# A change to a kernel

A Trainium2 kernel in raw Bass. Each change is traced through the code before it is run; then its result is given, and at the end why.

## The inputs

From the reference program:

~~~python
kernel_name = 'mk_prb_d1_jaxref_r4_0d889c'
_drawn_inputs = setup_inputs
def setup_inputs(seed: int=0):
    np.random.seed(seed)
    _w = jnp.asarray
    def _L0_attn_setup():
        import jax, jax.numpy as jnp
        import numpy as np
        B, S, E, H = (2, 512, 512, 16)
        NOPE, ROPE, VD = (128, 64, 128)
        QH = NOPE + ROPE
        LORA = 128
        ROPE_THETA = 10000.0
        EPS = 1e-06
        def _rope(xp, cos, sin):
            d2 = xp.shape[-1] // 2
            x1, x2 = (xp[..., :d2], xp[..., d2:])
            return jnp.concatenate([x1 * cos - x2 * sin, x2 * cos + x1 * sin], axis=-1)
        key = jax.random.key(seed)
        ks = jax.random.split(key, 5)
        sd = lambda n: 1.0 / np.sqrt(n)
        return {'x': jax.random.normal(ks[0], (B, S, E), jnp.float32), 'wq': jax.random.normal(ks[1], (E, H * QH), jnp.float32) * sd(E), 'wkv_a': jax.random.normal(ks[2], (E, LORA + ROPE), jnp.float32) * sd(E), 'wkv_b': jax.random.normal(ks[3], (LORA, H * (NOPE + VD)), jnp.float32) * sd(LORA), 'wo': jax.random.normal(ks[4], (H * VD, E), jnp.float32) * sd(H * VD), 'kv_norm_scale': jnp.ones((LORA,), jnp.float32)}
    _L0_attn_in = _L0_attn_setup()
    def _L0_ffn_setup():
        import math
        import jax, jax.numpy as jnp
        import numpy as np
        DIM = 512
        RANK = 8
        B, T = (4, 1024)
        def _orthogonal(key, n):
            a = jax.random.normal(key, (n, n), dtype=jnp.float32)
            q, r = jnp.linalg.qr(a)
            q = q * jnp.sign(jnp.diagonal(r))[None, :]
            return q
        key = jax.random.key(seed)
        kx, kf = jax.random.split(key)
        x = jax.random.normal(kx, (B, T, DIM), dtype=jnp.float32)
        fkeys = jax.random.split(kf, RANK)
        factors = jnp.stack([_orthogonal(fkeys[r], DIM) * (r + 1) ** (-0.5) for r in range(RANK)])
        bias = jnp.zeros((DIM,), dtype=jnp.float32)
        return {'x': x, 'factors': factors, 'bias': bias}
    _L0_ffn_in = _L0_ffn_setup()
    _d = {'L0_attn_x': _L0_attn_in['x'], 'L0_attn_wq': _L0_attn_in['wq'], 'L0_attn_wkv_a': _L0_attn_in['wkv_a'], 'L0_attn_wkv_b': _L0_attn_in['wkv_b'], 'L0_attn_wo': _L0_attn_in['wo'], 'L0_attn_kv_norm_scale': _L0_attn_in['kv_norm_scale'], 'L0_ffn_factors': _L0_ffn_in['factors'], 'L0_ffn_bias': _L0_ffn_in['bias']}
    _x0 = _d['L0_attn_x']
    _d['L0_attn_x'] = jax.random.normal(jax.random.fold_in(jax.random.key(seed), 1), (1, 2048, 512), dtype=_x0.dtype)
    del _x0
    return _d
def setup_inputs(seed=0):
    import zlib
    import numpy as np
    out = dict(_drawn_inputs(seed))
    spreads = {'L0_attn_kv_norm_scale': (1.0, 0.2), 'L0_ffn_bias': (0.0, 0.1)}
    factors = {}
    for name, (base, spread) in spreads.items():
        noise = np.random.default_rng([zlib.crc32(name.encode()), seed]).standard_normal(out[name].shape)
        drawn = base * np.exp(spread * noise) if base else spread * noise
        out[name] = jnp.asarray(drawn.astype(out[name].dtype))
    for name, factor in factors.items():
        out[name] = (out[name] * factor).astype(out[name].dtype)
    return out
~~~

## The kernel

This version passes the check below. Parts that the changes do not touch are left out, as marked.

~~~python
from contextlib import ExitStack
import numpy as np
import concourse.bass as bass
from concourse import mybir
F32, F32R = mybir.dt.float32, mybir.dt.float32r
F16, BF16 = mybir.dt.float16, mybir.dt.bfloat16
ALU = mybir.AluOpType
ACT = mybir.ActivationFunctionType
AX_X = mybir.AxisListType.X
P = 128
S, E, H = 2048, 512, 16
NOPE, ROPE, VD, LORA, RANK = 128, 64, 128, 128, 8
QH, HALF = NOPE + ROPE, ROPE // 2
CH = 512
NT, NC, KE, QT = S // P, S // CH, E // P, CH // P
NP = NT // 2
# ... lines 17 to 21 left out
NU = NC * H
SBANKS, OB, MB = 4, 4, 5
MBANKS = 3
NEX, NST = 4, 8
def chunk(i):
    return ORDER[i // H]
def pieces(c, r):
    w = [CH] * c + [(r + 1) * P]
    if c and r == 0:
        w[c - 1:] = [CH - P, 2 * P]
    return [(sum(w[:p]), n) for p, n in enumerate(w)]
FIRST = [sum(QT * (chunk(m) + 1) for m in range(i)) for i in range(NU + 1)]
PIECES = FIRST[NU]
def piece(i, r, p):
    return FIRST[i] + r * (chunk(i) + 1) + p
def rows_done(R):
# ... lines 38 to 87 stand in the diff
        if t < NT:
            pre.append(("xt", t))
        if t == 0:
            pre.append(("wabs", 0))
        if t == 2:
            pre += [("tq", 1), ("tkv", 1)]
        if t == 4:
# ... lines 95 to 101 stand in the diff
    ctx = ExitStack()
    with ctx:
        def sb(name, shape, dt):
            return ctx.enter_context(nc.sbuf_tensor(name, shape, dt))
        kTh = sb("kTh", [P, S], F32R)
        kTl = sb("kTl", [P, S], F32R)
        kRh = sb("kRh", [P, S], F32R)
        kRl = sb("kRl", [P, S], F32R)
        vH = sb("vH", [P, NT, LORA], F16)
        vL = sb("vL", [P, NT, LORA], F16)
        xT = sb("xT", [P, 2, KE, CH], F32R)
# ... lines 113 to 116 left out
        wA = sb("wA", [P, 2, 2, E], F32R)
        wP = sb("wP", [P, 2, E], F32R)
        wX = sb("wX", [P, 2, E], F32R)
        wKV = sb("wKV", [P, 2, 2 * P], F32R)
# ... lines 121 to 138 left out
        stats = sb("stats", [P, NT, 6], F32)
        mv = sb("mv", [P, NT, 2], F32)
        rstd = sb("rstd", [P, 3, NT], F32)
        ssq = sb("ssq", [P, 3, NT], F32)
        ps = ctx.enter_context(nc.psum_tensor("ps", [P, 8, CH], F32))
        with ExitStack() as stage_one:
            facs_sb = stage_one.enter_context(nc.sbuf_tensor("facs", [P, 3, E], F32))
            bias_sb = stage_one.enter_context(nc.sbuf_tensor("bias_all", [P, E], F32))
            ropen_sb = stage_one.enter_context(nc.sbuf_tensor("ropen", [P, NT, 2, HALF], F32))
            facbuf, biasb, ropen = [facs_sb[:, n, :] for n in range(3)], bias_sb[:, :], ropen_sb[:, :, :, :]
        wV = sb("wV", [P, 2, 2, E], F32R)
# ... lines 150 to 152 left out
        pT = sb("pT", [P, 2, 2 * NT, CH], F16)
# ... lines 154 to 158 left out
        wa = [q[:, 1, :, :].rearrange("p a n -> p (a n)")[:, i * KE * QH:(i + 1) * KE * QH].rearrange(
            "p (k n) -> p k n", k=KE) for i in range(2)]
        fsum = [ex[:, k4, :] for k4 in range(KE)]
        xn = rot
        kt = [tab[:, i, :].rearrange("p (t n) -> p t n", t=2) for i in range(2)]
        ktmp = junk[:, 2 * P:4 * P].bitcast(F32).rearrange("p (a t n) -> p a t n", a=2, t=2)
        wA_d = nc.dram_tensor("w_abs", [H, P, 2, E], F32).ap()
        wV_d = nc.dram_tensor("w_vo", [H, P, 2, E], F32).ap()
        wP_d = nc.dram_tensor("w_pe", [H // 2, P, 2, E], F32).ap()
        xT_d = nc.dram_tensor("x_t", [NC - 1, P, 2 * KE, CH], F32).ap()
        acc_d = nc.dram_tensor("x_ffn", [2, P, QT, E], F32).ap()
# ... lines 170 to 179 stand in the diff
            "d_ropen", "d_f0", "d_f1", "d_f2", "d_xTs", "d_accs0", "d_accs1", "d_acc", "d_xT", "d_out",
            "d_sA0", "d_sA1", "d_sV0", "d_sV1", "d_sP", "d_lA0", "d_lA1", "d_lV0", "d_lV1", "d_lP"]
        names += [f"d_pT{n}" for n in range(NST)]
        z = {n: ctx.enter_context(nc.semaphore("s_" + n)) for n in names}
        pre_uses, body_uses = bank_order()
        NPRE = len(pre_uses)
        uses = pre_uses + body_uses
        use = {k: n for n, k in enumerate(uses)}
        bank_of = [[MB, MB + 1, MB + 2, OB][n % 4] if n < NPRE else MB + (n - NPRE) % MBANKS
                   for n in range(len(uses))]
        def f(ap):
            return ap.bitcast(F32)
        def bank(key):
            return ps[:, bank_of[use[key]], :]
# ... lines 194 to 212 left out
        def kv_cols(m):
            return slice(0 if m < H else P, 2 * P if m >= 3 else P)
# ... lines 215 to 218 left out
        def _(e):
            def three(o, a, b, first=True, last=True):
                e.matmul(o, a[0], b[0], start=first, stop=False)
                e.matmul(o, a[0], b[1], start=False, stop=False)
                return e.matmul(o, a[1], b[0], start=False, stop=last)
            def count(key):
                return key[1] // 2 + 1 if key[0] == "pe" else key[1] + 1
            def free_bank(key):
                n = use[key]
                before = [m for m in range(max(0, n - 8), n) if bank_of[m] == bank_of[n]]
                if before:
                    e.wait_ge(z["v_" + uses[before[-1]][0]], count(uses[before[-1]]))
                return bank(key)
            def wq_transpose(h):
                b = free_bank(("tq", h))
                e.wait_ge(z["d_wq"], 16 * (h + 1))
                for k4 in range(KE):
                    ins = e.transpose(b[:, k4 * P:(k4 + 1) * P], wsq[:, k4, :], ident[:, :])
                ins.then_inc(z["p_tq"], 1)
            def kv_transpose(m):
                b = free_bank(("tkv", m))
                e.wait_ge(z["v_skv"], m + 1)
                for at in range(kv_cols(m).start, kv_cols(m).stop, P):
                    ins = e.transpose(b[:, at:at + P], wkv[:, at:at + P], ident[:, :])
                ins.then_inc(z["p_tkv"], 1)
            def w_abs(h):
                b = free_bank(("wabs", h))
                e.wait_ge(z["v_tq"], h + 1)
                e.wait_ge(z["v_tkv"], h + 1)
                for k4 in range(KE):
                    cols = slice(k4 * P, (k4 + 1) * P)
                    ins = three(b[:, cols], [wX[:, a, cols] for a in range(2)], [wKV[:, a, 0:P] for a in range(2)])
                ins.then_inc(z["p_wabs"], 1)
            def w_vo(h):
                b = free_bank(("wvo", h))
                e.wait_ge(z["v_wo"], h + 1)
                e.wait_ge(z["v_tkv"], h + 4)
                three(b, [wKV[:, a, P:2 * P] for a in range(2)], [wV[:, h % 2, a, :] for a in range(2)]).then_inc(
                    z["p_wvo"], 1)
            def transpose_x(t):
                b = free_bank(("xt", t))
                e.wait_ge(z["a_xn"], t + 1)
# ... lines 261 to 281 left out
            def ffn(t):
                b = free_bank(("ffn", t))
                if t == 0:
                    e.wait_ge(z["v_ff"], KE)
                for k4 in range(KE):
                    ins = three(b, [x_tile(t, a)[:, k4, :] for a in range(2)], [ff[:, a, k4, :] for a in range(2)],
                                k4 == 0, k4 == KE - 1)
                ins.then_inc(z["p_ffn"], 1)
            def q_latent(i):
                b = free_bank(("q", i))
                if i < H:
                    e.wait_ge(z["v_wabs"], i + 1)
# ... lines 294 to 297 left out
                for k4 in range(KE):
                    ins = three(b, [wA[:, i % 2, a, k4 * P:(k4 + 1) * P] for a in range(2)],
                                [xT[:, a, k4, :] for a in range(2)], k4 == 0, k4 == KE - 1)
                ins.then_inc(z["p_q"], 1)
            def q_rope(i):
                b = free_bank(("pe", i))
                if i < H:
                    e.wait_ge(z["v_wpe"], i // 2 + 1)
                else:
                    e.wait_ge(z["d_lP"], 16 * ((i - H) // 2 + 1))
                for k4 in range(KE):
                    ins = three(b, [wP[:, a, k4 * P:(k4 + 1) * P] for a in range(2)],
                                [xT[:, a, k4, :] for a in range(2)], k4 == 0, k4 == KE - 1)
                ins.then_inc(z["p_pe"], 1)
            def scores(i, r, p):
                n = piece(i, r, p)
                k0, keys = pieces(chunk(i), r)[p]
                b = s_bank(n)[:, 0:keys]
                qs, ks = slice(r * P, (r + 1) * P), slice(k0, k0 + keys)
                if n >= SBANKS:
# ... lines 318 to 324 stand in the diff
                e.matmul(b, q[:, i % 2, 0, qs], kTl[:, ks], start=False, stop=False)
                e.matmul(b, q[:, i % 2, 1, qs], kTh[:, ks], start=False, stop=False)
                if r == 0 and p == 0:
                    e.wait_ge(z["g_parts"], 2 * i + 2)
                e.matmul(b, q[:, i % 2, 2, qs], kRh[:, ks], start=False, stop=False)
                e.matmul(b, q[:, i % 2, 2, qs], kRl[:, ks], start=False, stop=True).then_inc(z["p_s"], 1)
            def values(i, part):
                c = chunk(i)
# ... lines 333 to 338 stand in the diff
                        for p, (k0, keys) in enumerate(pieces(c, r)):
                            if k0 <= j * P < k0 + keys and (j * P == k0 or j == part.start):
                                e.wait_ge(*landed(piece(i, r, p)))
                    ins = three(ps[:, OB, n0:], [vH[:, j, :], vL[:, j, :]],
                                [pT[:, i % 2, 2 * j + a, n0:] for a in range(2)], j == 0, j == tiles - 1)
                if part.stop == tiles:
                    ins.then_inc(z["p_pv"], 1)
            def head_output(n):
                i, t = divmod(n, QT)
                b = free_bank(("out", n))
                e.wait_ge(z["v_o"], i + 1)
                if i < H:
                    e.wait_ge(z["v_wvo"], i + 1)
                else:
                    e.wait_ge(z[f"d_lV{i % 2}"], 16 * ((i - H) // 2 + 1))
                three(b, [oT[:, a, t * P:(t + 1) * P] for a in range(2)],
                      [wV[:, i % 2, a, :] for a in range(2)]).then_inc(z["p_out"], 1)
            def fill(kind, n):
                if kind == "q":
                    q_latent(n)
                elif kind == "pe":
                    q_rope(n)
                elif kind == "pv":
                    values(*n)
                elif kind == "out":
                    head_output(n)
                elif kind == "wvo":
                    w_vo(n)
                elif kind == "tq":
                    wq_transpose(n)
                elif kind == "tkv":
# ... lines 370 to 375 stand in the diff
            for t in range(NT + 4):
                p = t // 2
                if t < NT:
                    transpose_x(t)
                if t == 0:
                    w_abs(0)
                if t == 2:
                    wq_transpose(1)
                    kv_transpose(1)
                if t == 4:
                    w_abs(1)
                if t % 2 == 1 and 0 <= p - 2 < NP:
                    keys(p - 2)
                if 0 <= t - 2 < NT:
# ... lines 390 to 396 stand in the diff
                    if i < NU:
                        for p in range(chunk(i) + 1):
                            scores(i, r, p)
                    for kind, n in fills(i, r):
                        fill(kind, n)
        @block.scalar
        def _(e):
            def normalize(t):
                e.wait_ge(z["v_nmr"], t // 2 + 1)
                if t >= 2:
                    e.wait_ge(z["p_xt"], t - 1)
                e.activation(xn[:, t % 2, :], acc_tile(t), ACT.Identity, bias=rstd[:, 2, t:t + 1],
                             scale=rstd[:, 1, t:t + 1]).then_inc(z["a_xn"], 1)
            def norm_scale(p2):
                ts = slice(2 * p2, 2 * p2 + 2)
                e.wait_ge(z["v_var"], p2 + 1)
                e.activation(rstd[:, 0, ts], mv[:, ts, 1], ACT.Sqrt, bias=eps[:, 0:1]).then_inc(z["a_sd"], 1)
            def latent(p2):
# ... lines 415 to 417 left out
                for i in range(2):
                    n = 2 * p2 + i
                    if n:
                        e.wait_ge(z["a_sq"], n)
                    e.activation(junk[:, 0:LORA], b[:, i, 0:LORA], ACT.Square,
                                 accum_out=ssq[:, 0, n:n + 1]).then_inc(z["a_sq"], 1)
                e.wait_ge(z["a_sq"], 2 * p2 + 2)
                e.activation(ssq[:, 1, ts], ssq[:, 0, ts], ACT.Sqrt, bias=eps[:, 1:2],
                             scale=1.0 / LORA).then_inc(z["a_rms"], 1)
            def value_parts(p2):
                ts = slice(2 * p2, 2 * p2 + 2)
                e.wait_ge(z["v_kk"], p2 + 1)
                e.activation(vH[:, ts, :], kt[p2 % 2][:, :, 0:LORA], ACT.Copy).then_inc(z["a_vH"], 1)
            def keys(p2):
                b = bank(("kT", p2))
                cols = slice(2 * p2 * P, (2 * p2 + 2) * P)
                e.wait_ge(z["p_kT"], p2 + 1)
                e.activation(kTh[:, cols], b[:, 0:2 * P], ACT.Copy)
                e.activation(kRh[:, cols], b[:, 2 * P:4 * P], ACT.Copy).then_inc(z["a_kT"], 1)
# ... lines 437 to 460 stand in the diff
                    e.wait_ge(z["p_pe"], i // 2)
                    e.wait_ge(z["d_sP"], 16 * (i // 2))
                e.activation(by4(wP[:, 0, :]), wsp[:, :, :], ACT.Copy).then_inc(z["a_wpe"], 1)
            def w_o(h):
                e.wait_ge(z["d_wo"], 16 * (h + 1))
                if h >= 2:
# ... lines 467 to 475 stand in the diff
            def rope_parts(i):
                e.wait_ge(z["g_rot"], i // 2 + 1)
                if i >= 2:
                    e.wait_ge(z["p_s"], FIRST[i - 1])
                e.activation(q[:, i % 2, 2, :], rot[:, 0, :], ACT.Copy).then_inc(z["a_parts"], 1)
            def exps(i, r, p):
                n = piece(i, r, p)
                k0, keys = pieces(chunk(i), r)[p]
                if p == 0:
                    e.wait_ge(z["v_nm"], i * QT + r + 1)
                    if r == 0 and i >= 2:
                        e.wait_ge(z["v_den"], i - 1)
                if n >= NEX:
                    e.wait_ge(z["g_pL"], n - NEX + 1)
                e.activation(ex[:, n % NEX, 0:keys], s_bank(n)[:, 0:keys], ACT.Exp,
                             bias=nm[:, (i * QT + r) % 4:(i * QT + r) % 4 + 1], scale=SCALE,
                             accum_out=ssum[:, i % 2, r, p:p + 1]).then_inc(z["a_exp"], 1)
            def high_parts(i, r, p):
                n = piece(i, r, p)
                k0, keys = pieces(chunk(i), r)[p]
                if n >= NST:
                    e.wait_ge(*landed(n - NST))
                elif n == 0:
                    e.wait_ge(z["d_accs0"], 16)
                    e.wait_ge(z["d_accs1"], 16)
                e.wait_ge(z["a_exp"], n + 1)
                e.activation(stage(n, keys)[:, :, 0, :], ex[:, n % NEX, 0:keys].rearrange("p (t n) -> p t n", n=P),
                             ACT.Copy).then_inc(z["a_pH"], 1)
            def read_output(i):
                e.wait_ge(z["p_pv"], i + 1)
                if i:
                    e.wait_ge(z["p_out"], i * QT)
                e.activation(oT[:, 0, :], ps[:, OB, :], ACT.Copy).then_inc(z["a_o"], 1)
            def fill(kind, n):
                if kind == "q":
                    q_latent(n)
                elif kind == "parts":
                    rope_parts(n)
# ... lines 514 to 535 stand in the diff
            norm_scale(1)
            for t in range(NT + 4):
                p = t // 2
                if t + 1 < NT:
                    normalize(t + 1)
                if t < NT:
                    transpose_x(t)
# ... lines 543 to 554 stand in the diff
                    w_pe(0)
                if t % 2 == 1 and 0 <= p - 2 < NP:
                    keys(p - 2)
                if t % 2 == 1 and 0 <= p - 1 < NP:
                    latent(p - 1)
                if t % 2 == 1 and p + 2 < NP:
                    norm_scale(p + 2)
            q_latent(0)
            for k4 in range(KE):
                e.wait_ge(z["g_fac"], NF - 2 * KE + k4 + 1)
                e.activation(ff[:, 0, k4, :], fsum[k4], ACT.Copy).then_inc(z["a_ff"], 1)
            rope_parts(0)
            for i in range(NU + 2):
                for r in range(QT):
                    last = chunk(i) if i < NU else -1
                    for p in range(last + 1):
# ... lines 571 to 576 left out
                    if last >= 0:
                        high_parts(i, r, last)
                    if last < 2 or r >= 2:
# ... lines 580 to 582 left out
        def _(e):
# ... lines 584 to 592 left out
            def norm_scale(p2):
                ts = slice(2 * p2, 2 * p2 + 2)
                e.wait_ge(z["a_sd"], p2 + 1)
                e.reciprocal(rstd[:, 1, ts], rstd[:, 0, ts]).then_inc(z["v_rstd"], 1)
                e.wait_ge(z["v_rstd"], p2 + 1)
                e.scalar_tensor_tensor(out=rstd[:, 2, ts], in0=mv[:, ts, 0], scalar=-1.0, in1=rstd[:, 1, ts],
                                       op0=ALU.mult, op1=ALU.mult).then_inc(z["v_nmr"], 1)
            def scale_kv(m):
                cols = kv_cols(m)
                if m == 0:
                    e.wait_ge(z["d_scl"], 16)
                e.wait_ge(z["d_wkv"], 16 * kv_loads(m))
# ... lines 605 to 621 stand in the diff
                    z["v_wpe"], 1)
            def w_o(h):
                e.wait_ge(z["a_wo"], h + 1)
# ... lines 625 to 633 stand in the diff
                    z["v_xt"], 1)
            def latent(p2):
                b = latent_bank(p2)
                ts = slice(2 * p2, 2 * p2 + 2)
                cos, sin = ropen[:, ts, 0, :], ropen[:, ts, 1, :]
                lo, hi = b[:, :, LORA:LORA + HALF], b[:, :, LORA + HALF:QH]
                kk = kt[p2 % 2]
                twice = kk[:, :, LORA:2 * P].rearrange("p t (a d n) -> p t a d n", a=2, d=2)
                r1, r2 = twice[:, :, 0, 0, :], twice[:, :, 1, 0, :]
                if p2 == 0:
                    e.wait_ge(z["d_ropen"], 16)
                e.wait_ge(z["a_rms"], p2 + 1)
                e.reciprocal(ssq[:, 2, ts], ssq[:, 1, ts]).then_inc(z["v_rr"], 1)
                if p2 >= 2:
                    e.wait_ge(z["p_kT"], p2 - 1)
                    e.wait_ge(z["v_vL"], p2 - 1)
# ... lines 650 to 658 left out
                e.tensor_tensor(r1, r1, ktmp[:, 0, :, :], ALU.subtract)
# ... lines 660 to 664 left out
            def value_parts(p2):
                ts = slice(2 * p2, 2 * p2 + 2)
                e.wait_ge(z["a_vH"], p2 + 1)
                e.tensor_tensor(vL[:, ts, :], kt[p2 % 2][:, :, 0:LORA], vH[:, ts, :], ALU.subtract).then_inc(
                    z["v_vL"], 1)
            def keys(p2):
                b = bank(("kT", p2))
                cols = slice(2 * p2 * P, (2 * p2 + 2) * P)
                e.wait_ge(z["a_kT"], p2 + 1)
                e.tensor_tensor(kTl[:, cols], b[:, 0:2 * P], f(kTh[:, cols]), ALU.subtract)
                e.tensor_tensor(kRl[:, cols], b[:, 2 * P:4 * P], f(kRh[:, cols]), ALU.subtract).then_inc(z["v_kT"], 1)
            def ffn(t):
                e.wait_ge(z["p_ffn"], t + 1)
                e.wait_ge(z["g_bias"], t + 1)
                e.scalar_tensor_tensor(out=acc_tile(t), in0=bank(("ffn", t)), scalar=float(RANK) ** -0.5,
                                       in1=acc_tile(t), op0=ALU.mult, op1=ALU.add).then_inc(z["v_ffn"], 1)
            def q_latent(i):
                e.wait_ge(z["a_q"], i + 1)
                e.tensor_tensor(q[:, i % 2, 1, :], bank(("q", i)), f(q[:, i % 2, 0, :]), ALU.subtract).then_inc(
                    z["v_q"], 1)
            def q_rope(i):
                b = bank(("pe", i))
# ... lines 687 to 693 left out
                e.tensor_tensor(rot[ROPE:P, 1, :], b[0:ROPE, :], tab[ROPE:P, 1, :], ALU.mult).then_inc(z["v_pe"], 1)
            def maxima(i, r, p):
                n = piece(i, r, p)
                c = chunk(i)
# ... lines 698 to 707 left out
            def row_max(i, r):
                c = chunk(i)
                R = i * QT + r
                m = gm[:, R % 4, 0:1]
                e.wait_ge(z["v_max"], piece(i, r, c) + 1)
# ... lines 713 to 716 left out
                if R >= 4:
                    e.wait_ge(z["a_exp"], rows_done(R - 4))
                e.scalar_tensor_tensor(out=nm[:, R % 4:R % 4 + 1], in0=m, scalar=-SCALE, in1=head[:, 0:1],
                                       op0=ALU.mult, op1=ALU.add).then_inc(z["v_nm"], 1)
            def denominators(i):
                c = chunk(i)
                s = ssum[:, i % 2, :, 0:c + 1]
                e.wait_ge(z["a_exp"], FIRST[i + 1])
# ... lines 725 to 727 left out
            def read_output(i):
                e.wait_ge(z["a_o"], i + 1)
                e.tensor_tensor(oT[:, 1, :], ps[:, OB, :], f(oT[:, 0, :]), ALU.subtract).then_inc(z["v_o"], 1)
            def head_output(n):
# ... lines 732 to 740 left out
                e.scalar_tensor_tensor(out=a, in0=bank(("out", n)), scalar=rden[:, i % 2, t:t + 1], in1=a,
                                       op0=ALU.mult, op1=ALU.add).then_inc(z["v_out"], 1)
            def fill(kind, n):
                if kind == "q":
                    q_latent(n)
                elif kind == "pe":
                    q_rope(n)
                elif kind == "pv":
                    if n[1].stop == QT * (chunk(n[0]) + 1):
                        read_output(n[0])
                elif kind == "out":
                    head_output(n)
                elif kind == "den":
                    denominators(n)
                elif kind == "wvo":
                    w_vo(n)
                elif kind == "tq":
                    wq_transpose(n)
                elif kind == "tkv":
# ... lines 760 to 769 stand in the diff
            scale_kv(0)
            wq_transpose(0)
            kv_transpose(0)
            norm_scale(0)
            norm_stats(1)
            norm_scale(1)
            for t in range(NT + 4):
                p = t // 2
                if t % 2 == 0 and 0 <= p - 2 < NP:
                    latent(p - 2)
                if t < NT:
                    transpose_x(t)
                if t == 0:
                    e.wait_ge(z["a_wa"], 1)
                    e.tensor_tensor(wa[1], wa_f, f(wa[0]), ALU.subtract).then_inc(z["v_wa"], 1)
                    w_abs(0)
                    scale_kv(1)
                if t == 2:
                    wq_transpose(1)
                    kv_transpose(1)
                if t == 4:
                    w_abs(1)
                if t % 2 == 0 and 0 <= p - 2 < NP:
                    value_parts(p - 2)
                if t == NT:
                    w_pe(0)
                if t % 2 == 1 and 0 <= p - 2 < NP:
                    keys(p - 2)
                if p + 2 < NP:
                    if t % 2 == 0:
                        norm_stats(p + 2)
                    else:
                        norm_scale(p + 2)
            q_rope(0)
            q_latent(0)
# ... lines 805 to 811 stand in the diff
                    if i < NU:
                        for p in range(chunk(i) + 1):
                            maxima(i, r, p)
                        row_max(i, r)
                    for kind, n in fills(i, r):
                        fill(kind, n)
        @block.gpsimd
        def _(e):
            def factor(i):
                r, k4 = divmod(i, KE)
                if r == 0:
# ... lines 823 to 828 left out
                    e.wait_ge(z["g_fac"], i - 2 * KE + 1)
                e.tensor_tensor(fsum[k4], fsum[k4], facbuf[n], ALU.add).then_inc(z["g_fac"], 1)
            def add_bias(t):
                if t == 0:
                    e.wait_ge(z["d_bias"], 16)
                    e.wait_ge(z["a_xn"], NT)
                e.tensor_tensor(acc_tile(t), acc_tile(t), biasb, ALU.add).then_inc(z["g_bias"], 1)
            def q_rope(i):
                e.wait_ge(z["v_pe"], i // 2 + 1)
                e.tensor_tensor(rot[:, 0, :], rot[:, 0, :], rot[:, 1, :], ALU.add).then_inc(z["g_rot"], 1)
            def rope_parts(i):
                e.wait_ge(z["a_parts"], i + 1)
                if i == 0:
                    e.wait_ge(z["g_rot"], 1)
                elif i % H == 0:
                    e.wait_ge(z["g_pL"], FIRST[i])
                else:
                    e.wait_ge(z["g_pL"], piece(i - 1, 1, chunk(i - 1)) + 1)
                hi = q[:, i % 2, 2, :]
                for half in range(2):
                    src = slice((2 * half + i % 2) * HALF, (2 * half + i % 2 + 1) * HALF)
                    dst = slice((2 * half + 1 - i % 2) * HALF, (2 * half + 2 - i % 2) * HALF)
                    e.tensor_tensor(hi[dst, :], rot[src, 0, :], f(hi[src, :]), ALU.subtract).then_inc(
                        z["g_parts"], 1)
                    e.wait_ge(z["g_parts"], 2 * i + half + 1)
            def low_parts(i, r, p):
                n = piece(i, r, p)
                k0, keys = pieces(chunk(i), r)[p]
                s = stage(n, keys)
                e.wait_ge(z["a_pH"], n + 1)
                e.tensor_tensor(s[:, :, 1, :], ex[:, n % NEX, 0:keys].rearrange("p (t n) -> p t n", n=P),
                                s[:, :, 0, :], ALU.subtract).then_inc(z["g_pL"], 1)
# ... lines 861 to 874 left out
            for t in range(NT):
                add_bias(t)
            for i in range(NU):
                for r in range(QT):
                    for p in range(chunk(i) + 1):
                        low_parts(i, r, p)
                    for kind, n in fills(i, r):
                        if kind == "pe":
                            q_rope(n)
                        elif kind == "parts":
                            rope_parts(n)
        @block.sync
        def _(e):
# ... lines 888 to 896 left out
            def load_wq(h):
                if h:
                    e.wait_ge(z["p_tq"], h)
                e.dma_start(wsq[:, :, :], wqv[:, :, h * QH:h * QH + NOPE]).then_inc(z["d_wq"], 16)
            def load_wkv(m):
                if m:
                    e.wait_ge(z["p_tkv"], m)
# ... lines 904 to 908 left out
            def load_wo(h):
                if h:
                    e.wait_ge(z["v_wo"], h)
                e.dma_start(wso[:, :], wo[h * VD:(h + 1) * VD, :]).then_inc(z["d_wo"], 16)
            def load_wp(i):
                if i:
                    e.wait_ge(z["v_wpe"], i // 2)
# ... lines 916 to 931 left out
            def store_abs(h):
                e.wait_ge(z["v_wabs"], h + 1)
                e.dma_start(wA_d[h], f(wA[:, h % 2, :, :])).then_inc(z[f"d_sA{h % 2}"], 16)
            def store_vo(h):
                e.wait_ge(z["v_wvo"], h + 1)
                e.dma_start(wV_d[h], f(wV[:, h % 2, :, :])).then_inc(z[f"d_sV{h % 2}"], 16)
            def store_pe(i):
                e.wait_ge(z["v_wpe"], i // 2 + 1)
                e.dma_start(wP_d[i // 2], f(wP[:, :, :])).then_inc(z["d_sP"], 16)
            def load_abs(i):
                if i < H + 2:
                    e.wait_ge(z[f"d_sA{i % 2}"], 16 * (H // 2))
                e.wait_ge(z["p_q"], i - 1)
                e.dma_start(f(wA[:, i % 2, :, :]), wA_d[i % H]).then_inc(z[f"d_lA{i % 2}"], 16)
            def load_vo(i):
# ... lines 947 to 949 left out
                e.dma_start(f(wV[:, i % 2, :, :]), wV_d[i % H]).then_inc(z[f"d_lV{i % 2}"], 16)
# ... lines 951 to 961 left out
                    e.dma_start(f(xT[:, a, :, :]), xT_d[ORDER[k], :, a * KE:(a + 1) * KE, :]).then_inc(z["d_xT"], 16)
            def load_residual(k):
                e.wait_ge(z["d_out"], 16 * QT * (k - 1))
                e.dma_start(acc[:, k % 2, :, :], acc_d[ORDER[k]]).then_inc(z["d_acc"], 16)
            def store_output(k, t):
                e.wait_ge(z["v_out"], (k * H + H - 1) * QT + t + 1)
                row = ORDER[k] * CH + t * P
                e.dma_start(out[row:row + P, :], acc[:, k % 2, t, :]).then_inc(z["d_out"], 16)
            def transpose(i, r, p):
                n = piece(i, r, p)
                k0, keys = pieces(chunk(i), r)[p]
# ... lines 973 to 979 stand in the diff
                e.dma_start_transpose(
                    pT[:, i % 2, 2 * (k0 // P):2 * (k0 + keys) // P, r * P:(r + 1) * P],
                    stage(n, keys).rearrange("p t a n -> p (t a n)")).then_inc(landed(n)[0], 16)
            load_x(0)
            load_wq(0)
            e.dma_start(scl[:, :], kvs.rearrange("(p a) -> p a", a=1)).then_inc(z["d_scl"], 16)
            load_wkv(0)
            e.dma_start(wa_f, wkv_a.rearrange("(k p) n -> p k n", p=P)).then_inc(z["d_wa"], 16)
            load_x(1)
            load_x(2)
            facs = iter(range(NF))
            for _, i in zip(range(KE + 3), facs):
# ... lines 992 to 995 left out
            for p in range(3, NP):
# ... lines 997 to 1000 left out
            for t in range(NT):
                for _, i in zip(range(3), facs):
# ... lines 1003 to 1008 left out
            e.wait_ge(z["p_kT"], NP)
            e.wait_ge(z["v_vL"], NP)
# ... lines 1011 to 1015 left out
            for c in range(2):
                e.wait_ge(z["v_ffn"], QT * (c + 1))
                e.dma_start(acc_d[c], acc_st[:, c, :, :]).then_inc(z[f"d_accs{c}"], 16)
            for i in range(NU + 2):
                k, h = divmod(i, H)
                for r in range(QT):
                    if i < NU:
                        for p in range(chunk(i) + 1):
                            transpose(i, r, p)
                    if r == 0:
                        if 1 <= i and i + 1 < H:
                            store_abs(i + 1)
                        if H <= i - 1 < NU:
                            load_vo(i - 1)
                    if r == 1:
                        if H <= i + 3 < NU:
# ... lines 1032 to 1039 left out
                    if r == 2:
# ... lines 1041 to 1046 left out
                        if i % 2 and H <= i + 3 < NU:
                            load_pe(i + 3)
                    if r == 1 and h == H - 3 and k + 1 < NC:
                        e.wait_ge(z["v_pe"], (k + 1) * H // 2)
# ... lines 1051 to 1057 left out
            e.wait_ge(z["d_out"], 16 * NT)
# ... lines 1059 to 1062 left out
def rope_tables():
# ... lines 1064 to 1069 left out
    by_pos = np.stack([cos, sin], 1).reshape(NT, P, 2, HALF).transpose(1, 0, 2, 3)
    return by_row, np.ascontiguousarray(by_pos)
def kernel(L0_attn_x, L0_attn_wq, L0_attn_wkv_a, L0_attn_wkv_b, L0_attn_wo, L0_attn_kv_norm_scale,
# ... lines 1073 to 1076 left out
    arrays = {"x": np.ascontiguousarray(L0_attn_x).reshape(S, E), "wq": L0_attn_wq, "wkv_a": L0_attn_wkv_a,
              "wkv_b": L0_attn_wkv_b, "wo": L0_attn_wo, "kvs": L0_attn_kv_norm_scale,
# ... lines 1079 to 1087 left out
~~~

## The check

Each version is built for the chip and then run in the instruction-level simulator with its race detector on. The run must end, and the outputs must be finite and agree with the reference within bounds. A version can fail by a data race, a semaphore race, a deadlock, NaN or inf, wrong values, a read of memory that it has not written, or a refusal by the build. The simulator fills memory that was never written with NaN and refuses most reads of bytes that still belong to an earlier tile.

## Change 1, to the kernel above

~~~diff
--- before.py
+++ after.py
@@ -38,50 +38,58 @@
     i, r = divmod(R, QT)
     return piece(i, r, chunk(i)) + 1
 def pe_at(e):
-    return (e - 1, 1) if e % H == 0 else (e - 2, 3)
+    return (e - 1, 0) if e % H == 0 else (e - 2, 3)
 def value_tiles(i, r):
     if not 1 <= i <= NU:
         return range(0)
     n = QT * (chunk(i - 1) + 1)
-    cuts = (0, 0, n // 3, 2 * n // 3, n) if i < NU and chunk(i) >= 2 else (0, 0, 0, n // 2, n)
+    c = chunk(i) if i < NU else 0
+    cuts = (0, 0, 0, 0, n) if c == 0 else (0, 0, 0, n // 2, n) if c == 1 else (0, 0, n // 3, 2 * n // 3, n)
     return range(cuts[r], cuts[r + 1])
 def fills(i, r):
     out = []
     if r == 0:
-        if i + 2 <= H + 2:
-            out.append(("skv", i + 2))
         for e in range(2, H, 2):
             if i == max(0, e - 3):
                 out.append(("wpe", e))
+        if 1 <= i <= H:
+            out.append(("wo", i - 1))
         if i + 1 < NU:
             out.append(("q", i + 1))
+        if i + 2 <= H + 2:
+            out.append(("skv", i + 2))
+    if 2 <= i:
+        out.append(("out", (i - 2) * QT + r))
+    if i == 0:
+        out += [("ffn", t) for t in range(NT // 2, NT) if (t - NT // 2 + 1) // 2 == r or (r == 3 and t == NT - 1)]
     if r == 1:
         if 1 <= i <= H:
-            out.append(("wo", i - 1))
+            out.append(("wo_low", i - 1))
+        for e in range(2, H, 2):
+            if i == max(0, e - 3):
+                out.append(("wpe_low", e))
+        if i + 2 < H:
+            out.append(("tq", i + 2))
         if i + 2 <= H + 2:
             out.append(("tkv", i + 2))
         if 1 <= i <= NU:
             out.append(("den", i - 1))
         if i + 1 < NU and (i + 1) % H:
             out.append(("parts", i + 1))
-    if r == 2:
-        if i + 2 < H:
-            out.append(("tq", i + 2))
-        if 1 <= i <= H:
-            out.append(("wvo", i - 1))
-    if r == 3 and i + 2 < H:
-        out.append(("wabs", i + 2))
-    if 2 <= i:
-        out.append(("out", (i - 2) * QT + r))
     for e in range(2, NU, 2):
         if (i, r) == pe_at(e):
             out.append(("pe", e))
-    if r == 3 and i + 1 < NU and (i + 1) % H == 0:
-        out.append(("parts", i + 1))
     if value_tiles(i, r):
         out.append(("pv", (i - 1, value_tiles(i, r))))
+    if r == 2:
+        if 1 <= i <= H:
+            out.append(("wvo", i - 1))
+        if i + 2 < H:
+            out.append(("wabs", i + 2))
+        if i + 1 < NU and (i + 1) % H == 0:
+            out.append(("parts", i + 1))
     return out
-IN_BANKS = ("q", "pe", "tkv", "wvo", "tq", "wabs", "out")
+IN_BANKS = ("q", "pe", "tkv", "wvo", "tq", "wabs", "out", "ffn")
 def bank_order():
     pre = [("tq", 0), ("tkv", 0)]
     for t in range(NT + 4):
@@ -95,7 +103,7 @@
             pre.append(("wabs", 1))
         if t % 2 == 1 and 0 <= t // 2 - 2 < NP:
             pre.append(("kT", t // 2 - 2))
-    pre += [("pe", 0), ("q", 0)] + [("ffn", t) for t in range(NT)]
+    pre += [("pe", 0), ("q", 0)] + [("ffn", t) for t in range(NT // 2)]
     body = [k for i in range(NU + 2) for r in range(QT) for k in fills(i, r) if k[0] in IN_BANKS]
     return pre, body
 def build(nc, x, wq, wkv_a, wkv_b, wo, kvs, factors, bias, rope_t, rope_n, out):
@@ -170,10 +178,10 @@
         names = [
             "p_tq", "p_tkv", "p_wabs", "p_wvo", "p_xt", "p_kva", "p_kT", "p_ffn", "p_pe", "p_q", "p_out",
             "p_s", "p_pv",
-            "a_wa", "a_sd", "a_xn", "a_xt", "a_sq", "a_rms", "a_vH", "a_kT", "a_ff", "a_tq", "a_tkv", "a_wabs",
-            "a_wpe", "a_wo", "a_wvo", "a_q", "a_parts", "a_o", "a_exp", "a_pH",
+            "a_wa", "a_sd", "a_xn", "a_xt", "a_sq", "a_rms", "a_vH", "a_kT", "a_ff",
+            "a_wpe", "a_wo", "a_q", "a_parts", "a_o", "a_exp", "a_pH",
             "v_wa", "v_bn", "v_var", "v_rstd", "v_nmr", "v_xt", "v_rr", "v_kva", "v_rope", "v_kk", "v_vL",
-            "v_kT", "v_ff", "v_skv", "v_tq", "v_tkv", "v_wabs", "v_wpe", "v_wo", "v_wvo", "v_q", "v_pe",
+            "v_kT", "v_ff", "v_skv", "v_tq", "v_tkv", "v_wabs", "v_tq_hi", "v_tkv_hi", "v_wabs_hi", "v_wvo_hi", "v_wpe", "v_wo", "v_wvo", "v_q", "v_pe",
             "v_rm", "v_nm", "v_ffn", "v_ts", "v_den", "v_o", "v_out", "v_max",
             "g_zero", "g_const", "g_fac", "g_bias", "g_rot", "g_parts", "g_pL",
             "d_wq", "d_wo", "d_wp", "d_wkv", "d_scl", "d_tab", "d_x0", "d_x1", "d_w", "d_wa", "d_bias",
@@ -318,7 +326,7 @@
                     e.wait_ge(z["a_exp"], n - SBANKS + 1)
                 elif n == 0:
                     e.wait_ge(z["v_kva"], NP)
-                    e.wait_ge(z["v_ffn"], NT)
+                    e.wait_ge(z["v_kT"], NP)
                 if r == 0 and p == 0:
                     e.wait_ge(z["v_q"], i + 1)
                 e.matmul(b, q[:, i % 2, 0, qs], kTh[:, ks], start=True, stop=False)
@@ -333,6 +341,10 @@
                 tiles = QT * (c + 1)
                 if part.start == 0 and i:
                     e.wait_ge(z["v_o"], i)
+                elif part.start == 0:
+                    last = [k for k, b in zip(pre_uses, bank_of) if b == OB][-1]
+                    e.wait_ge(z["v_" + last[0]], count(last))
+                    e.wait_ge(z["v_vL"], NP)
                 for j in part:
                     n0 = max(0, j - QT * c) * P
                     for r in range(n0 // P, QT):
@@ -370,6 +382,8 @@
                     kv_transpose(n)
                 elif kind == "wabs":
                     w_abs(n)
+                elif kind == "ffn":
+                    ffn(n)
             e.wait_ge(z["g_const"], 1)
             wq_transpose(0)
             kv_transpose(0)
@@ -390,7 +404,7 @@
                     latent_product(t - 2)
             q_rope(0)
             q_latent(0)
-            for t in range(NT):
+            for t in range(NT // 2):
                 ffn(t)
             for i in range(NU + 2):
                 for r in range(QT):
@@ -437,24 +451,6 @@
             def transpose_x(t):
                 e.wait_ge(z["p_xt"], t + 1)
                 e.activation(x_tile(t, 0), by4(bank(("xt", t))), ACT.Copy).then_inc(z["a_xt"], 1)
-            def wq_transpose(h):
-                e.wait_ge(z["p_tq"], h + 1)
-                if h:
-                    e.wait_ge(z["p_wabs"], h)
-                e.activation(wX[:, 0, :], bank(("tq", h)), ACT.Copy).then_inc(z["a_tq"], 1)
-            def kv_transpose(m):
-                cols = kv_cols(m)
-                e.wait_ge(z["p_tkv"], m + 1)
-                if m:
-                    e.wait_ge(z["p_wabs"], min(m, H))
-                if m > 3:
-                    e.wait_ge(z["p_wvo"], m - 3)
-                e.activation(wKV[:, 0, cols], bank(("tkv", m))[:, cols], ACT.Copy).then_inc(z["a_tkv"], 1)
-            def w_abs(h):
-                e.wait_ge(z["p_wabs"], h + 1)
-                if h >= 2:
-                    e.wait_ge(z[f"d_sA{h % 2}"], 16 * (h // 2))
-                e.activation(wA[:, h % 2, 0, :], bank(("wabs", h)), ACT.Copy).then_inc(z["a_wabs"], 1)
             def w_pe(i):
                 e.wait_ge(z["d_wp"], 64 * (i // 2 + 1))
                 if i:
@@ -467,9 +463,6 @@
                     e.wait_ge(z["p_out"], (h - 1) * QT)
                     e.wait_ge(z[f"d_sV{h % 2}"], 16 * (h // 2))
                 e.activation(wV[:, h % 2, 0, :], wso[:, :], ACT.Copy).then_inc(z["a_wo"], 1)
-            def w_vo(h):
-                e.wait_ge(z["p_wvo"], h + 1)
-                e.activation(wV[:, h % 2, 0, :], bank(("wvo", h)), ACT.Copy).then_inc(z["a_wvo"], 1)
             def q_latent(i):
                 e.wait_ge(z["p_q"], i + 1)
                 e.activation(q[:, i % 2, 0, :], bank(("q", i)), ACT.Copy).then_inc(z["a_q"], 1)
@@ -514,22 +507,12 @@
                 elif kind == "pv":
                     if n[1].stop == QT * (chunk(n[0]) + 1):
                         read_output(n[0])
-                elif kind == "wvo":
-                    w_vo(n)
-                elif kind == "tq":
-                    wq_transpose(n)
-                elif kind == "tkv":
-                    kv_transpose(n)
-                elif kind == "wabs":
-                    w_abs(n)
                 elif kind == "wo":
                     w_o(n)
                 elif kind == "wpe":
                     w_pe(n)
             e.wait_ge(z["g_zero"], 1)
             e.activation(ssq[:, 0, 0:1], eps[:, 0:1], ACT.Sqrt, bias=eps[:, 0:1])
-            wq_transpose(0)
-            kv_transpose(0)
             e.wait_ge(z["g_const"], 1)
             norm_scale(0)
             normalize(0)
@@ -543,12 +526,6 @@
                 if t == 0:
                     e.wait_ge(z["d_wa"], 16)
                     e.activation(wa[0], wa_f, ACT.Copy).then_inc(z["a_wa"], 1)
-                    w_abs(0)
-                if t == 2:
-                    wq_transpose(1)
-                    kv_transpose(1)
-                if t == 4:
-                    w_abs(1)
                 if t % 2 == 0 and 0 <= p - 2 < NP:
                     value_parts(p - 2)
                 if t == NT:
@@ -605,17 +582,32 @@
                 e.tensor_tensor(wkv[:, cols], wkv[:, cols], scl[:, 0:1].broadcast_to([P, cols.stop - cols.start]),
                                 ALU.mult).then_inc(z["v_skv"], 1)
             def wq_transpose(h):
-                e.wait_ge(z["a_tq"], h + 1)
-                e.tensor_tensor(wX[:, 1, :], bank(("tq", h)), f(wX[:, 0, :]), ALU.subtract).then_inc(z["v_tq"], 1)
+                b = bank(("tq", h))
+                e.wait_ge(z["p_tq"], h + 1)
+                if h:
+                    e.wait_ge(z["p_wabs"], h)
+                e.tensor_copy(wX[:, 0, :], b).then_inc(z["v_tq_hi"], 1)
+                e.wait_ge(z["v_tq_hi"], h + 1)
+                e.tensor_tensor(wX[:, 1, :], b, f(wX[:, 0, :]), ALU.subtract).then_inc(z["v_tq"], 1)
             def kv_transpose(m):
                 cols = kv_cols(m)
-                e.wait_ge(z["a_tkv"], m + 1)
-                e.tensor_tensor(wKV[:, 1, cols], bank(("tkv", m))[:, cols], f(wKV[:, 0, cols]), ALU.subtract).then_inc(
-                    z["v_tkv"], 1)
+                b = bank(("tkv", m))[:, cols]
+                e.wait_ge(z["p_tkv"], m + 1)
+                if m:
+                    e.wait_ge(z["p_wabs"], min(m, H))
+                if m > 3:
+                    e.wait_ge(z["p_wvo"], m - 3)
+                e.tensor_copy(wKV[:, 0, cols], b).then_inc(z["v_tkv_hi"], 1)
+                e.wait_ge(z["v_tkv_hi"], m + 1)
+                e.tensor_tensor(wKV[:, 1, cols], b, f(wKV[:, 0, cols]), ALU.subtract).then_inc(z["v_tkv"], 1)
             def w_abs(h):
-                e.wait_ge(z["a_wabs"], h + 1)
-                e.tensor_tensor(wA[:, h % 2, 1, :], bank(("wabs", h)), f(wA[:, h % 2, 0, :]), ALU.subtract).then_inc(
-                    z["v_wabs"], 1)
+                b = bank(("wabs", h))
+                e.wait_ge(z["p_wabs"], h + 1)
+                if h >= 2:
+                    e.wait_ge(z[f"d_sA{h % 2}"], 16 * (h // 2))
+                e.tensor_copy(wA[:, h % 2, 0, :], b).then_inc(z["v_wabs_hi"], 1)
+                e.wait_ge(z["v_wabs_hi"], h + 1)
+                e.tensor_tensor(wA[:, h % 2, 1, :], b, f(wA[:, h % 2, 0, :]), ALU.subtract).then_inc(z["v_wabs"], 1)
             def w_pe(i):
                 e.wait_ge(z["a_wpe"], i // 2 + 1)
                 e.tensor_tensor(by4(wP[:, 1, :]), wsp[:, :, :], by4(f(wP[:, 0, :])), ALU.subtract).then_inc(
@@ -625,9 +617,11 @@
                 e.tensor_tensor(wV[:, h % 2, 1, :], wso[:, :], f(wV[:, h % 2, 0, :]), ALU.subtract).then_inc(
                     z["v_wo"], 1)
             def w_vo(h):
-                e.wait_ge(z["a_wvo"], h + 1)
-                e.tensor_tensor(wV[:, h % 2, 1, :], bank(("wvo", h)), f(wV[:, h % 2, 0, :]), ALU.subtract).then_inc(
-                    z["v_wvo"], 1)
+                b = bank(("wvo", h))
+                e.wait_ge(z["p_wvo"], h + 1)
+                e.tensor_copy(wV[:, h % 2, 0, :], b).then_inc(z["v_wvo_hi"], 1)
+                e.wait_ge(z["v_wvo_hi"], h + 1)
+                e.tensor_tensor(wV[:, h % 2, 1, :], b, f(wV[:, h % 2, 0, :]), ALU.subtract).then_inc(z["v_wvo"], 1)
             def transpose_x(t):
                 e.wait_ge(z["a_xt"], t + 1)
                 e.tensor_tensor(x_tile(t, 1), by4(bank(("xt", t))), f(x_tile(t, 0)), ALU.subtract).then_inc(
@@ -760,10 +754,12 @@
                     kv_transpose(n)
                 elif kind == "wabs":
                     w_abs(n)
-                elif kind == "wo":
+                elif kind == "wo_low":
                     w_o(n)
-                elif kind == "wpe":
+                elif kind == "wpe_low":
                     w_pe(n)
+                elif kind == "ffn":
+                    ffn(n)
                 elif kind == "skv":
                     scale_kv(n)
             norm_stats(0)
@@ -805,7 +801,7 @@
             for k4 in range(KE):
                 e.wait_ge(z["a_ff"], k4 + 1)
                 e.tensor_tensor(ff[:, 1, k4, :], fsum[k4], f(ff[:, 0, k4, :]), ALU.subtract).then_inc(z["v_ff"], 1)
-            for t in range(NT):
+            for t in range(NT // 2):
                 ffn(t)
             for i in range(NU + 2):
                 for r in range(QT):
@@ -973,7 +969,7 @@
                 if r == 0 and p == 0:
                     if i < 2:
                         e.wait_ge(z["d_xTs"], 16 * (NC - 1))
-                        e.wait_ge(z["p_ffn"], NT)
+                        e.wait_ge(z["p_ffn"], (i + 1) * NT // 2)
                     else:
                         e.wait_ge(z["p_pv"], i - 1)
                 e.wait_ge(z["g_pL"], n + 1)
~~~

### Trace

1. Hunks in order.
- `pe_at`: for e % H == 0, row 1 becomes row 0.
- `value_tiles`: new cuts.
- `fills`: reordered. `wo` and `wpe` gain `_low` halves at r 1, `tq` moves to r 1, `wabs` moves from r 3 to r 2, `parts` for (i+1) % H == 0 moves from r 3 to r 2, and half of `ffn` joins i = 0.
- `IN_BANKS` and `bank_order`: eight `ffn` uses move to the body.
- Names: `a_tq`, `a_tkv`, `a_wabs`, `a_wvo` go; four `v_*_hi` come.
- PE: `scores` n = 0 waits `v_kT` instead of `v_ffn`; `values` gains waits; `ffn` fill.
- ACT: four copy routines and their calls go.
- DVE: the same four copy the high part themselves; `wo_low`, `wpe_low`, `ffn` fills.
- Sync: `transpose` waits `p_ffn` at `(i + 1) * NT // 2`.

2. `ffn` split, t = 8..15, test `(t - 8 + 1) // 2 == r`. t = 8 gives r 0; 9, 10 give r 1; 11, 12 give r 2; 13, 14 give r 3; 15 gives 4 and is caught by the `or`. All eight appear once, in increasing order, so `p_ffn` and `v_ffn` still count t + 1. The bias store waits `v_ffn` at 4 and 8, both met in the preamble.

3. Is PSUM safe with `ffn` in the rotating banks? Body banks are MB + (n − NPRE) % 3. `free_bank` waits on `"v_" + kind` with `count`, which for `ffn` is t + 1, and `v_ffn` follows the DVE read. PE and DVE walk the same fills. The values bank OB = 4 is also used in the preamble. The added lines wait for `v_` of the last preamble use of OB before its first use by `values`, so that bank is free.

4. Are scores at n = 0 still covered without `v_ffn`? They read `kTh`, `kTl`, `kRh`, `kRl`; `v_kT` at NP follows both DVE subtractions, each behind `a_kT`. `v_kva` stays for the latent banks. Values read `vL`, now behind `v_vL` at NP, which follows `a_vH`. `ex` overlays `fsum`: PE `ffn(0)` waits `v_ff` at KE before any score, and exps reach back through `v_nm` to `v_max` to scores. Covered.

5. Is pT overwritten while `ffn` still reads x tiles? Transposes of head 0 write pT[:, 0] behind p_ffn ≥ 8, head 1 writes pT[:, 1] behind 16. `x_tile` is left out, so which tiles lie in which half cannot be settled from print. pT[:, 0] is 32 × 512 × 2 = 32 KiB, two chunks of 16 KiB, which agrees with eight tiles. No printed line contradicts the split.

6. DVE high copies. `wq_transpose` waits `p_tq` h + 1 and `p_wabs` h, copies from PSUM to `wX[:, 0, :]`, waits `v_tq_hi`, then subtracts. The removed ACT waits (`p_tq`, `p_tkv`, `p_wabs`, `p_wvo`, `d_sA`) all reappear on DVE. The self wait matters, since the Trainium skill's VectorE page says the drain does not make a same-engine read-after-write safe; the `_hi` waits supply it. VectorE may read PSUM, with one PSUM tensor input per instruction, which holds here. For `w_vo`, the high half of wV was read by `w_o` on DVE earlier, and PE `w_vo` has finished reading by `p_wvo`.

7. Producer order inside fills at a middle trip, i = 5. r 0: ACT `wo` 4, DVE `skv` 7. r 1: DVE `wo_low` 4, `tq` 7, `tkv` 7. r 2: `wvo` 4 waits `v_wo` 5 and `v_tkv` 8, both given at r 1; `wabs` 7 waits `v_tq` 8 and `v_tkv` 8. DVE `kv_transpose(7)` waits `p_wabs` 7 (given by `wabs` 6 at i = 4) and `p_wvo` 4 (`wvo` 3 at i = 4). No cycle there. `wpe` 2 at (0, 0) and its low half at (0, 1) precede `pe` 2 at (0, 3).

8. `pe` 16 now at (15, 0). `q` 16 is appended earlier in the same row. `rot` is still read by `parts` 15, which stands at (14, 1), a row group before. The DVE waits in `q_rope` are left out; the order of fills gives them nothing impossible to wait for.

9. `parts` 16 is moved to (15, 2) by `if i + 1 < NU and (i + 1) % H == 0` under `if r == 2`. Does every engine that executes it have its inputs by then? ACT `rope_parts(16)` waits `g_rot` at 9, given after `pe` 16 at (15, 0), and `p_s` at FIRST[15], the scores through head 14. Both are met at (15, 2).

10. GpSimd `rope_parts(16)`: `a_parts` ≥ 17 comes from ACT. Then, as 16 % H == 0 and i is not 0:
`elif i % H == 0: e.wait_ge(z["g_pL"], FIRST[i])`.
This line is not in the diff. FIRST[16] is the number of pieces of heads 0 to 15, the sum of QT * (chunk + 1). `g_pL` is raised once per piece by `low_parts`, on GpSimd itself:
`s[:, :, 0, :], ALU.subtract).then_inc(z["g_pL"], 1)`.
The GpSimd body runs, for each r, the `low_parts` of that row and then `fills(i, r)`. At (15, 2) it has issued rows 0 to 2 of head 15, so `g_pL` can reach FIRST[16] − (chunk(15) + 1) at most.

11. Could something else supply the missing increments? The remaining chunk(15) + 1 pieces are `low_parts(15, 3, p)`, later in the same instruction stream, behind the wait. In the printed text only `low_parts` raises `g_pL`, and `piece` numbering ties each count to its own piece: n = FIRST[15] + 3 * (chunk + 1) + p is the row 3 piece. The number of pieces per row is at least one for any ORDER, so the gap is never zero. Formerly the same fill stood at r = 3, after row 3's pieces, where the target was exactly reached. GpSimd therefore waits for its own future instruction.

12. What stalls after it: sync's `transpose(15, 3, p)` waits `g_pL` n + 1; ACT `exps` waits `g_pL` n − NEX + 1 and stops a few pieces on; scores wait `a_exp`, maxima wait `p_s`. All engines drain to a halt. Other heads (parts i % H ≠ 0) wait only for row 1 of the previous head, which at r = 1 is already issued, so heads 0 to 14 run.

13. Weighing: the one uncertain place is the pT overlay at i = 0, whose lines are left out but whose sizes agree. The `g_pL` wait is certain on every schedule and met at the end of the first chunk. Forecast: the simulator stops with GpSimd blocked at `parts` 16, a deadlock.

Verdict before the run: it deadlocks (chance of passing: 3 in 100).

### Result

The version deadlocked.

~~~text
DeadlockException: Deadlock detected!
simulate(): machine quiescent with 36 timeline(s) still parked — deadlock:
  core 0 I-12528: parked on SemWait { wait: SyncWait { sync_type: semaphore, id: 156, ant_name: Some("s_v_nm"), wait_mode: sem_ge_imm, wait_value: Some(65), wait_reg: None }, receive_overhead_ns: 4 }
  core 0 I-17039: parked on SemWait { wait: SyncWait { sync_type: semaphore, id: 111, ant_name: Some("s_p_s"), wait_mode: sem_ge_imm, wait_value: Some(257), wait_reg: None }, receive_overhead_ns: 7 }
  core 0 I-20698: parked on SemWait { wait: SyncWait { sync_type: semaphore, id: 169, ant_name: Some("s_g_pL"), wait_mode: sem_ge_imm, wait_value: Some(256), wait_reg: None }, receive_overhead_ns: 35 }
  core 0 I-22666: parked on SemWait { wait: SyncWait { sync_type: semaphore, id: 169, ant_name: Some("s_g_pL"), wait_mode: sem_ge_imm, wait_value: Some(253), wait_reg: None }, receive_overhead_ns: 0 }
[cut]
~~~

## Trying a fix

Steps 10 and 11 found this. The `s_g_pL` wait for 256 is GpSimd's, with FIRST[16] = 256, while rows 0 to 2 of head 15 raise it only to 252. Sync waits for 253. ACT's 65 on `s_v_nm` and the 257 on `s_p_s` belong to head 16. The message is cut.

~~~diff
--- before.py
+++ after.py
@@ -838,5 +838,5 @@
                     e.wait_ge(z["g_rot"], 1)
                 elif i % H == 0:
-                    e.wait_ge(z["g_pL"], FIRST[i])
+                    e.wait_ge(z["g_pL"], piece(i - 1, 2, chunk(i - 1)) + 1)
                 else:
                     e.wait_ge(z["g_pL"], piece(i - 1, 1, chunk(i - 1)) + 1)
~~~

The wait now asks for 252, which the pieces already issued by (15, 2) supply; heads 32 and 48 follow the same rule. Those pieces come after `q_rope(16)` at (15, 0), so its write of `rot` is still covered, and `a_parts` follows `g_rot` as well. The count moves with `fills`, so no new increment is needed. The risk is a fault in a later chunk, hidden so far, most likely in waits of `q_rope` or of loads that are left out. Chance of passing: 85 in 100.

The patched version passed the check.

The run confirms that the kernel no longer deadlocks in the simulator; the patched version was not run on a chip. The patch cures the fault: GpSimd waits only for pieces issued before its fill. It gives up nothing of the change, as `parts` 16 stays at (15, 2), and no other printed place needs mending. "The count moves with `fills`" is false: the patch writes row 2 as a literal, so a move to a row before it would need another edit. "Those pieces come after `q_rope(16)`" holds only for rows 1 and 2 of head 15, and that is enough, since the count of 252 needs the last piece of row 2.

## Why change 1 failed

An engine must not wait for increments that stand later in its own queue. The rule comes from the code, with the Trainium skill's statement that each engine has its own instruction stream; a chip would hang too (not run).

In the kernel before the change the same wait stood in row 3, after the last piece of head 15, where its count was due.

The trace in hindsight. The trace's forecast was right. Steps 9 to 11 decided it.

Step 12 is false on two waits. "ACT `exps` waits `g_pL` n − NEX + 1 and stops a few pieces on": pieces 252 to 255 need 249 to 252, all reached, and ACT parks in piece 256, on `v_nm` 65. "scores wait `a_exp`": piece 256 needs 253 and 256 is reached, so it is held by `g_parts` 34.

Step 2's "bias store" is the store of `acc_st` to `acc_d`.

Step 5 rested on the left-out `x_tile`, and step 8 on left-out waits of `q_rope`; the patched version keeps those lines, which settles both for the simulator.

To carry over. When a fill moves to an earlier row, recount every semaphore it waits for that its own engine raises, using only the increments that stand before its new place in that engine's stream.
